# A change to a kernel

A Trainium2 kernel in raw Bass. Each change is traced through the code before it is run; then its result is given, and at the end why.

## The inputs

From the reference program:

~~~python
kernel_name = 'mk_cond_seq_d1_seqx_r2_8b4419'
_drawn_inputs = setup_inputs
def setup_inputs(seed: int=0):
    np.random.seed(seed)
    _w = jnp.asarray
    def _rec_inputs():
        import jax
        import jax.numpy as jnp
        _rk = jax.random.key(seed)
        x = -0.0003929 + 0.9999 * jax.random.normal(jax.random.fold_in(_rk, 1), (4, 1024, 512), jnp.float32)
        _lenS = 1024 - jax.random.randint(jax.random.fold_in(_rk, 7), (4,), 0, max(1, 1024 // 4) + 1, jnp.int32)
        _lenS2 = 1024 - jax.random.randint(jax.random.fold_in(_rk, 8), (4,), 0, max(1, 1024 // 4) + 1, jnp.int32)
        cond_256 = -0.0209273 + 1.04763 * jax.random.normal(jax.random.fold_in(_rk, 11), (4, 128), jnp.float32)
        return (x, cond_256)
    x, cond_256 = _rec_inputs()
    def _L0_cond_setup():
        import jax, jax.numpy as jnp
        import numpy as np
        EPS = 1e-06
        def act_quant(x):
            scale = 127.0 / jnp.clip(jnp.max(jnp.abs(x), axis=-1, keepdims=True), 1e-05, None)
            return jnp.clip(jnp.round(x * scale), -128.0, 127.0) / scale
        def weight_quant(w):
            scale = 1.0 / jnp.clip(jnp.mean(jnp.abs(w)), 1e-05, None)
            return jnp.clip(jnp.round(w * scale), -1.0, 1.0) / scale
        key = jax.random.key(seed)
        k0, k1, k2, k3, k4 = jax.random.split(key, 5)
        B, S, D, FF, C = (4, 2048, 512, 2048, 128)
        return {'x': jax.random.normal(k0, (B, S, D), jnp.float32), 'cond': jax.random.normal(k1, (B, C), jnp.float32), 'norm_w': jax.random.normal(k2, (D, C), jnp.float32) * 0.02, 'up_w': jax.random.normal(k3, (2 * FF, D), jnp.float32) * 0.02, 'down_w': jax.random.normal(k4, (D, FF), jnp.float32) * 0.02}
    _L0_cond_all = _L0_cond_setup()
    _L0_cond_in = {k: v for k, v in _L0_cond_all.items() if k in ('norm_w', 'up_w', 'down_w')}
    del _L0_cond_all
    return {'x': x, 'cond_256': cond_256, 'L0_cond_norm_w': _L0_cond_in['norm_w'], 'L0_cond_up_w': _L0_cond_in['up_w'], 'L0_cond_down_w': _L0_cond_in['down_w']}
def setup_inputs(seed=0):
    import zlib
    import numpy as np
    out = dict(_drawn_inputs(seed))
    spreads = {}
    factors = {}
    for name, (base, spread) in spreads.items():
        noise = np.random.default_rng([zlib.crc32(name.encode()), seed]).standard_normal(out[name].shape)
        drawn = base * np.exp(spread * noise) if base else spread * noise
        out[name] = jnp.asarray(drawn.astype(out[name].dtype))
    for name, factor in factors.items():
        out[name] = (out[name] * factor).astype(out[name].dtype)
    return out
~~~

## The kernel

This version passes the check below. Parts that the changes do not touch are left out, as marked.

~~~python
import math
from contextlib import ExitStack
import concourse.bass as bass
from concourse import mybir
P = 128
ALU = mybir.AluOpType
ACT = mybir.ActivationFunctionType
F32 = mybir.dt.float32
I32 = mybir.dt.int32
FP16 = mybir.dt.float16
BF16 = mybir.dt.bfloat16
AX = mybir.AxisListType
# ... lines 13 to 20 left out
OA21 = -1
OA22, OA11, OA12, OS3, OS1, OS2, OS4 = range(7)
XB11, XT1, XT2, XT3, XB21, XB22, XN4, XB12 = range(8)
NOP = 7
# ... lines 25 to 33 left out
):
    T, D = x_rows.shape
    NB, _, cols = x_cols.shape
    C, B = cond_t.shape
    J = up_t.shape[0]
    KT = D // P
    TB = T // NB
    HB = TB // 2
    TT = TB // P
    WJ = 2 * KT * P
    WO = NOP * 2 * P
    WA = 4 * 2 * P
    WS = 4 * 2 * P
    WL = WA + WS
    PAD = 2 * P
    XO = NOP * 2 * HB
    PER_B = NB // B
    DC = WJ // D
# ... lines 52 to 75 stand in the diff
    def made_at(c, k):
        return made_before(c) + made(c).index(k) + 1
    Q_ORDER = [*range(2, J), 0, 1]
# ... lines 79 to 84 stand in the diff
        def sb(name, shape, dt):
            return ctx.enter_context(nc.sbuf_tensor(name, shape, dt))
        def sem(name):
            return ctx.enter_context(nc.semaphore(name))
        lo_dram = nc.dram_tensor("w_lo_dram", [J, P, WL], FP16, kind="Internal").ap()
        w_hi = sb("w_hi", [P, PAD + J * WO], FP16)
        w_lo = sb("w_lo", [P, LS * WL], FP16)
        w_unscale = sb("w_unscale", [P, J], F32)
        dw = sb("dw", [P, J * D], BF16)
        sums = sb("sums", [P, 2 * WS], F32)
        xt = sb("xt", [P, KT, TB], F32)
        xs = sb("xs", [P, 2, D], F32)
        res = sb("res", [P, 2, D], F32)
        ta = sb("ta", [P, 2, HB], F32)
        tb = sb("tb", [P, 2, HB], F32)
# ... lines 100 to 102 left out
        p5 = sb("p5", [P, 2, HB], F32)
        h = sb("h", [P, (J + 2) * TB], F32)
# ... lines 105 to 114 stand in the diff
                    *[xt[:, k, :] for k in range(KT)]]
        cond_sb = p5[:, 0, 0:B]
# ... lines 117 to 124 left out
        sumsq = sb("sumsq", [P, TT], F32)
        ms = sb("ms", [P, TT], F32)
        rs = sb("rs", [P, TT], F32)
        rs_t = sb("rs_t", [P, TT], F32)
        row_max = sb("row_max", [P, TT], F32)
        row_rec = sb("row_rec", [P, TT], F32)
        row_scale = sb("row_scale", [P, TT], F32)
        dequant = sb("dequant", [P, 2, TT], F32)
        d_sums = sb("d_sums", [P, ND], F32)
        d_sum = sb("d_sum", [P, 1], F32)
        d_one = sb("d_one", [P, 1], F32)
        d_total = sb("d_total", [P, 1], F32)
        d_mean = sb("d_mean", [P, 1], F32)
        d_scale = sb("d_scale", [P, 1], F32)
        ident = sb("ident", [P, P], F32)
        ps_v = ctx.enter_context(nc.psum_tensor("ps_v", [P, NV, TB], F32))
        ps_g = ctx.enter_context(nc.psum_tensor("ps_g", [P, NG, TB], F32))
        ps_y = ctx.enter_context(nc.psum_tensor("ps_y", [P, 2, TB], F32))
# ... lines 143 to 145 left out
        up_loaded = [sem(f"up_loaded{k}") for k in range(RS)]
        sum_loaded = [sem("sum_loaded0"), sem("sum_loaded1")]
        down_sum_loaded = [sem(f"down_sum_loaded{k}") for k in range(4)]
# ... lines 149 to 161 stand in the diff
        cs_scaled = sem("cs_scaled")
        cs_peak = sem("cs_peak")
# ... lines 164 to 170 left out
        s_step = sem("s_step")
        w_hi_ready = sem("w_hi_ready")
# ... lines 173 to 179 stand in the diff
        d_step = sem("d_step")
        d_scale_ready = sem("d_scale_ready")
        d_pass = sem("d_pass")
        dw_ready = sem("dw_ready")
        sumsq_first = sem("sumsq_first")
        sumsq_ready = sem("sumsq_ready")
# ... lines 186 to 189 left out
        t_ready = sem("t_ready")
        x_hi_ready = sem("x_hi_ready")
        x_lo_ready = sem("x_lo_ready")
# ... lines 193 to 198 left out
        val_ready = sem("val_ready")
# ... lines 200 to 212 left out
        q_act_ready = sem("q_act_ready")
        y_ready = sem("y_ready")
# ... lines 215 to 227 stand in the diff
            return {
                XB11: xt[:, 0:2, 0:HB],
                XB12: xt[:, 0:2, HB:TB],
                XT1: ta[:],
                XT2: tb[:],
                XT3: xt[:, 0:2, HB:TB],
                XB21: xt[:, 2:4, 0:HB],
                XB22: xt[:, 2:4, HB:TB],
# ... lines 236 to 254 stand in the diff
            def load_up(j):
                if j >= RS:
                    sp.wait_ge(w_ready, j - RS + 1)
                sp.dma_start(raw[j % RS], up_t[j]).then_inc(up_loaded[j % RS], 16)
            def store_lo(j):
                sp.wait_ge(w_ready, j + 1)
                sp.dma_start(lo_dram[j][:, 0:WA], w_lo[:, (j % LS) * WL:(j % LS) * WL + WA]).then_inc(lo_stored[j % LS], 16)
# ... lines 262 to 268 stand in the diff
                stored, _ = sum_store(k)
                sp.wait_ge(ws_ready, k + 1)
                sp.dma_start(lo_dram[k][:, WA:WL], sum_tile(k)).then_inc(stored, 16)
            def load_lo(n):
                j = n % J
                sp.wait_ge(val_ready, n - LS + 1)
# ... lines 275 to 282 stand in the diff
                        sp.wait_ge(stored, count)
                    sp.dma_start(w_lo[:, at + PAD:at + WL], lo_dram[j][:, PAD:WL]).then_inc(lo_loaded[n % LS], 16)
                else:
# ... lines 286 to 299 stand in the diff
                c, i = divmod(NB * TT - 6 + k, TT)
                sp.dma_start(res_late[k], x_rows[c][:, i * D:(i + 1) * D]).then_inc(late_loaded[k], 16)
            def store_late(k):
                u = NB * TT - 6 + k
                c, i = divmod(u, TT)
                sp.wait_ge(y_done, u + 1)
                sp.dma_start(out[c][:, i * D:(i + 1) * D], res_late[k]).then_inc(late_stored, 16)
            def load_res(c, i):
                u = y_tile(c, i)
                if u >= 2:
                    sp.wait_ge(y_stored[u % 2], 16 * (u // 2))
                else:
                    sp.wait_ge(dw_ready, J)
                sp.dma_start(res[:, u % 2, :], x_rows[c][:, i * D:(i + 1) * D]).then_inc(res_loaded[u % 2], 16)
            def store_y(c, i):
                u = y_tile(c, i)
                sp.wait_ge(y_done, u + 1)
                sp.dma_start(out[c][:, i * D:(i + 1) * D], res[:, u % 2, :]).then_inc(y_stored[u % 2], 16)
            def load_down_sum(k):
                if k >= 4:
# ... lines 320 to 327 stand in the diff
            sp.dma_start(cond_sb, cond_t).then_inc(consts_loaded, 16)
            sp.dma_start(norm_sb, norm_t).then_inc(consts_loaded, 16)
            sp.dma_start(xs_first, x_rows[0]).then_inc(xs_first_loaded, 16)
            load_up(0)
# ... lines 332 to 339 stand in the diff
                    if j + RS < J:
                        load_up(j + RS)
# ... lines 342 to 367 stand in the diff
                    store_y(b - 2, j)
                if b == NB - 1 and j in (4, 5, 6):
                    if j == 4:
                        sp.wait_ge(x_lo_ready, made_before(NB))
# ... lines 372 to 379 left out
            for half in range(2):
                sp.wait_ge(y_done, NB * TT + half)
                sp.dma_start(out[NB - 1][:, (TT - 1) * D + half * D // 2:(TT - 1) * D + (half + 1) * D // 2],
                             res_late[5][:, half * D // 2:(half + 1) * D // 2]).then_inc(late_stored, 16)
            for k in range(2):
                sp.wait_ge(y_stored[k], (NB * TT - 6) // 2 * 16)
            sp.wait_ge(late_stored, 7 * 16)
        @block.tensor
        def _(pe):
            met = set()
            def product(n, op, xop, bank, half, start=False):
                b, j = divmod(n, J)
                if (b, xop) not in met:
                    met.add((b, xop))
                    pe.wait_ge(x_hi_ready, made_at(b, xop))
                    pe.wait_ge(x_lo_ready, made_at(b, xop))
# ... lines 396 to 403 stand in the diff
                    pe.matmul(to, w_hi[:, wh:wh + P], hi, start=start and kt == 0, stop=False, skip_group_check=True)
                    pe.matmul(to, w_hi[:, wh:wh + P], lo, start=False, stop=False, skip_group_check=True)
                    last = pe.matmul(to, w_lo[:, wl:wl + P], hi, start=False, stop=(kt == 1), skip_group_check=True)
                return last
            def direct_first(n):
                b, j = divmod(n, J)
                if b == 0:
# ... lines 411 to 417 stand in the diff
                product(n, OA21, XB12, ps_v[:, n % NV, :], 1)
                if n >= NG:
                    pe.wait_ge(g_ready, n - NG + 1)
                product(n, OA11, XB11, ps_g[:, n % NG, :], 0, start=True)
                product(n, OA11, XB12, ps_g[:, n % NG, :], 1)
            def direct_second(n):
                product(n, OA12, XB21, ps_g[:, n % NG, :], 0)
                product(n, OA12, XB22, ps_g[:, n % NG, :], 1).then_inc(gate_ready, 1)
                product(n, OA22, XB21, ps_v[:, n % NV, :], 0)
                product(n, OA22, XB22, ps_v[:, n % NV, :], 1).then_inc(val_ready, 1)
            def first_pair(n):
                pe.wait_ge(lo_loaded[n % LS], 16 * ((n - J) // LS + 1))
                if n < 3 * J:
                    pe.wait_ge(ws_ready, n % J + 1)
# ... lines 432 to 435 left out
                product(n, OS1, XT1, bank, 1).then_inc(pair_ready, 1)
            def second(n):
                pe.wait_ge(pair_copied, 2 * (sevens(n) + 1))
                product(n, OS2, XT2, ps_v[:, n % NV, :], 0).then_inc(u2_ready, 1)
            def third(n):
                pe.wait_ge(g_seeded, sevens(n) + 1)
                product(n, OS3, XT3, ps_v[:, n % NV, :], 0).then_inc(u3_ready, 1)
            def gates(n):
                bank = ps_g[:, n % NG, :]
                product(n, OA12, XB21, bank, 0)
                product(n, OS4, XB22, bank, 1).then_inc(gate_ready, 1)
            def fourth(n):
                pe.wait_ge(v2_ready, sevens(n) + 1)
                product(n, OA22, XN4, ps_v[:, n % NV, :], 0).then_inc(val_ready, 1)
            def turn(k, column):
                return pe.transpose(ps_y[:, 1, k * P:(k + 1) * P], column.to_broadcast([P, P]), ident[:])
            def turn_peak(j):
# ... lines 453 to 455 left out
                turn(j % 2, peak[:, j % 2:j % 2 + 1]).then_inc(w_rows, 1)
# ... lines 457 to 495 left out
            turn(2, peak[:, 2:3]).then_inc(cs_rows, 1)
# ... lines 497 to 500 left out
            for n in range(NJ + 1):
# ... lines 502 to 505 left out
                elif n < NJ:
# ... lines 507 to 515 left out
                    direct_second(n)
                if b == 0 and j + 2 < J:
# ... lines 518 to 526 stand in the diff
                    if n == spread_rs_at(c):
                        spread_rs(c)
# ... lines 529 to 539 left out
            banks = [ps_v[:, 0, :], ps_v[:, 1, :], ps_v[:, 2, :], ps_g[:, 0, 0:D // 2], ps_g[:, 1, 0:D // 2]]
            def last_down(j, i):
                first, end = (0, D) if i < TT - 1 else (0, D // 2) if i == TT - 1 else (D // 2, D)
# ... lines 543 to 561 left out
        def _(act):
            def copies(n):
                act.wait_ge(pair_ready, sevens(n) + 1)
                act.wait_ge(g_ready, n - NG + 1)
                act.copy(ps_g[:, n % NG, 0:HB], ps_v[:, n % NV, 0:HB]).then_inc(pair_copied, 1)
                if sevens(n) >= 2:
                    act.wait_ge(v2_ready, sevens(n) - 1)
                act.copy(p5[:, sevens(n) % 2, :], ps_v[:, n % NV, HB:TB]).then_inc(pair_copied, 1)
            def gelu(n):
                act.wait_ge(gate_ready, n + 1)
                if n < J:
                    act.wait_ge(w_unscaled, n + 1)
                if n >= 3:
                    act.wait_ge(h_max_ready, n - 2)
                act.activation(g[:, n % 3, :], ps_g[:, n % NG, :], ACT.Gelu,
                               scale=w_unscale[:, n % J:n % J + 1]).then_inc(g_ready, 1)
            def absolute(n):
                b, j = divmod(n, J)
                at = h_home(b, j) * TB
                act.wait_ge(h_ready, n + 1)
                act.activation(g[:, n % 3, :], h[:, at:at + TB], ACT.Abs).then_inc(h_abs_ready, 1)
# ... lines 583 to 595 stand in the diff
                    act.wait_ge(xn_ready, c * KT + 2)
# ... lines 597 to 633 stand in the diff
                act.activation(dw[:, k * D:(k + 1) * D], down_raw[k % 6], ACT.Copy, bias=-ROUND).then_inc(dw_ready, 1)
            square(0, 0)
            square(0, 1)
            weight_bound(0)
            weight_bound(1)
            weight_high(0)
            high(0, XB11)
            high(0, XB12)
            high(0, XB21)
            high(0, XB22)
            for n in range(NJ + 2):
# ... lines 645 to 676 stand in the diff
                if 1 <= b < NB - 1:
                    if j == 2:
                        high(b + 1, XB11)
                        high(b + 1, XT1)
                        high(b + 1, XT2)
                        high(b + 1, XT3)
# ... lines 683 to 700 stand in the diff
                act.activation(h[:, at:at + TB], h[:, at:at + TB], ACT.Copy, bias=ROUND).then_inc(round_step, 1)
                act.wait_ge(round_step, (j + 1) // 2)
# ... lines 703 to 705 left out
        def _(pool):
            pool.memset(ident[:], 0.0).then_inc(ident_ready, 1)
            pool.wait_ge(ident_ready, 1)
            pool.affine_select(out=ident[:], in_=ident[:], compare_op=ALU.not_equal, fill=1.0, base=0,
                               pattern=[[-1, P]], channel_multiplier=1).then_inc(ident_ready, 1)
            def sum_weights(k):
                a21, a22, a11, a12 = [sums[:, (k % 2) * WS + i * 2 * P:(k % 2) * WS + (i + 1) * 2 * P] for i in range(4)]
                pool.wait_ge(sum_loaded[k % 2], (k // 2 + 1) * 16)
                pool.tensor_tensor(a22, a21, a22, ALU.add).then_inc(s_step, 1)
                pool.wait_ge(s_step, 4 * k + 1)
                pool.tensor_tensor(a21, a11, a21, ALU.subtract).then_inc(s_step, 1)
                pool.wait_ge(s_step, 4 * k + 2)
                pool.tensor_tensor(a11, a22, a11, ALU.subtract).then_inc(s_step, 1)
                pool.wait_ge(s_step, 4 * k + 3)
                pool.tensor_tensor(a12, a12, a11, ALU.subtract).then_inc(s_step, 1)
# ... lines 721 to 730 left out
            def quantize_down(k):
                part = down_raw[k % 6]
                pool.wait_ge(down_loaded[k % 6], (k // 6 + 1) * 16)
                pool.tensor_scalar(part, part, d_scale[:], ROUND, ALU.mult, ALU.add).then_inc(d_pass, 1)
                pool.wait_ge(d_pass, 2 * k + 1)
                pool.tensor_scalar(part, part, ROUND + 1.0, ROUND - 1.0, ALU.min, ALU.max).then_inc(d_pass, 1)
# ... lines 737 to 754 stand in the diff
                a, p = peak_all[:, slot:slot + 1], p2[:, slot:slot + 1]
                dve.wait_ge(step, count)
                dve.tensor_scalar(p.bitcast(I32), a.bitcast(I32), EXPONENT, None, ALU.bitwise_and).then_inc(step, 1)
                dve.wait_ge(step, count + 1)
                return dve.tensor_scalar(scale.bitcast(I32), p.bitcast(I32), -1.0,
                                         float((254 << 23) + int(math.log2(top)) * (1 << 23)), ALU.mult, ALU.add)
            def weight_scale(j):
                slot = j % 2
                dve.wait_ge(w_rows, j + 1)
                dve.tensor_reduce(peak_all[:, slot:slot + 1], ps_y[:, 1, slot * P:(slot + 1) * P], AX.X,
# ... lines 765 to 768 left out
            def weight_low(j):
                dve.wait_ge(w_scaled, j + 1)
                dve.wait_ge(w_hi_ready, j + 1)
                if j >= LS:
                    dve.wait_ge(val_ready, j - LS + 1)
                    dve.wait_ge(lo_stored[j % LS], 16 * (j // LS))
                dve.scalar_tensor_tensor(out=w_lo[:, (j % LS) * WL:(j % LS) * WL + WA], in0=raw[j % RS],
                                         scalar=w_scale[:, j:j + 1], in1=w_hi[:, wb(j) - PAD:wb(j) - PAD + WA],
# ... lines 777 to 788 stand in the diff
                                         scalar=w_scale[:, k:k + 1], in1=w_hi[:, wb(k) + WA - PAD:wb(k) + WO],
                                         op0=ALU.mult, op1=ALU.subtract).then_inc(ws_ready, 1)
            def rsqrt(c):
                base = c * RS_STEPS
                if c == 0:
                    dve.wait_ge(sumsq_first, TT)
                else:
                    dve.wait_ge(sumsq_ready, c * TT)
                if c >= 1:
                    dve.wait_ge(rs_rows, c)
                dve.tensor_scalar(ms[:], sumsq[:], 1.0 / D, EPS, ALU.mult, ALU.add).then_inc(rs_step, 1)
# ... lines 800 to 803 left out
                dve.tensor_scalar(rs[:].bitcast(I32), rs_t[:].bitcast(I32), -1.0, float(RSQRT_SEED),
                                  ALU.mult, ALU.add).then_inc(rs_step, 1)
                dve.wait_ge(rs_step, base + 3)
                for k in range(3):
# ... lines 808 to 812 left out
                    last = dve.scalar_tensor_tensor(out=rs[:], in0=rs_t[:], scalar=1.5, in1=rs[:],
                                                    op0=ALU.add, op1=ALU.mult)
# ... lines 815 to 819 left out
            def norm(c, kt):
                dve.wait_ge(rs_rows, c + 1)
                dve.wait_ge(xt_loaded, (c + 1) * 16)
                at = kt * B + c // PER_B
# ... lines 824 to 830 stand in the diff
                elif k == XT2:
                    dve.wait_ge(xn_ready, c * KT + 4)
                    dve.wait_ge(t_ready, before + 1)
# ... lines 834 to 841 stand in the diff
                    dve.wait_ge(t_ready, before + 2)
                    dve.wait_ge(x_lo_ready, made_at(c, XT1))
                    dve.tensor_tensor(ta[:], xt[:, 2:4, 0:HB], tb[:], ALU.subtract).then_inc(t_ready, 1)
            def low(c, k):
                at = x_at(c, k)
                dve.wait_ge(x_hi_ready, made_at(c, k))
                dve.tensor_tensor(x_lo[:, at:at + 2 * HB].rearrange("p (a n) -> p a n", a=2), operand(k),
                                  x_hi[:, at:at + 2 * HB].rearrange("p (a n) -> p a n", a=2),
                                  ALU.subtract).then_inc(x_lo_ready, 1)
            def seed_gate(n):
                dve.wait_ge(u2_ready, sevens(n) + 1)
                dve.tensor_tensor(ps_g[:, n % NG, HB:TB], ps_v[:, n % NV, 0:HB], p5[:, sevens(n) % 2, :],
                                  ALU.add).then_inc(g_seeded, 1)
            def second_val(n):
                dve.wait_ge(u3_ready, sevens(n) + 1)
                dve.tensor_tensor(ps_v[:, n % NV, HB:TB], ps_v[:, n % NV, 0:HB], p5[:, sevens(n) % 2, :],
                                  ALU.add).then_inc(v2_ready, 1)
            def hidden(n):
                b, j = divmod(n, J)
                at = h_home(b, j) * TB
                dve.wait_ge(val_ready, n + 1)
# ... lines 863 to 890 left out
            def row_dequant(b):
                if b == 0:
                    dve.wait_ge(d_step, 5)
# ... lines 894 to 899 left out
            def rounded(b, j, to):
                at = h_home(b, j) * TB
                dve.wait_ge(scaled_ready, b * J + (Q_AT[j] if b < NB - 1 else j) + 1)
                if 1 <= b < NB - 1:
                    dve.wait_ge(y_ready, b * TT)
                dve.tensor_scalar(to[:, j * TB:(j + 1) * TB], h[:, at:at + TB], ROUND, ROUND, ALU.add,
                                  ALU.subtract).then_inc(q_ready, 1)
            def residual(b, i, bank):
# ... lines 908 to 917 left out
                dve.scalar_tensor_tensor(out=tile, in0=bank, scalar=dequant[:, b % 2, i:i + 1],
                                         in1=tile, op0=ALU.mult, op1=ALU.add).then_inc(y_done, 1)
            dve.wait_ge(cs_matmul, 1)
            dve.tensor_scalar(cs_raw, ps_y[:, 0, 0:KT * B], 1.0, None, ALU.add).then_inc(cs_step, 1)
            dve.wait_ge(cs_step, 1)
            dve.tensor_reduce(peak[:, 2:3], cs_raw, AX.X, ALU.max, apply_absolute_value=True).then_inc(cs_peak, 1)
            dve.wait_ge(cs_rows, 1)
            dve.tensor_reduce(peak_all[:, 2:3], ps_y[:, 1, 2 * P:3 * P], AX.X, ALU.max).then_inc(cs_step, 1)
# ... lines 926 to 932 left out
            for i in range(2, TT):
                tile = xs_first[:, i * D:(i + 1) * D]
                dve.wait_ge(xs_first_loaded, 16)
                dve.scalar_tensor_tensor(out=tile, in0=tile, scalar=1.0, in1=tile, op0=ALU.mult, op1=ALU.mult,
                                         accum_out=sumsq[:, i:i + 1]).then_inc(sumsq_first, 1)
# ... lines 938 to 940 left out
            norm(0, 0)
            norm(0, 1)
            weight_low(0)
            low(0, XB11)
            low(0, XB12)
            norm(0, 2)
            norm(0, 3)
            low(0, XB21)
            low(0, XB22)
            for n in range(NJ + 2):
# ... lines 951 to 953 left out
                if b == 0 and j + 1 < J:
                    weight_scale(j + 1)
# ... lines 956 to 966 stand in the diff
                    peak_of(n - 2)
                if b >= 2 and j < 4 and n < NJ:
                    residual(b - 2, j, ps_y[:, j % 2, :])
# ... lines 970 to 974 left out
                    scaled(b - 1, t)
                if n < NJ and in_seven(n):
# ... lines 977 to 1021 stand in the diff
                    dve.wait_ge(d_step, 4)
                    dve.tensor_scalar(d_mean[:], d_total[:], 1.0 / (J * P * D), CLIP, ALU.mult,
                                      ALU.max).then_inc(d_step, 1)
                    dve.wait_ge(d_step, 5)
                    dve.reciprocal(d_scale[:], d_mean[:]).then_inc(d_scale_ready, 1)
# ... lines 1027 to 1033 stand in the diff
                        difference(b + 1, XT1)
                        difference(b + 1, XT2)
                        low(b + 1, XB11)
                        difference(b + 1, XT3)
# ... lines 1038 to 1047 stand in the diff
            residual(NB - 2, 0, ps_y[:, 0, :])
            row_scales(NB - 1)
            row_dequant(NB - 1)
            residual(NB - 2, 1, ps_y[:, 1, :])
# ... lines 1052 to 1055 left out
            residual(NB - 2, 2, ps_y[:, 0, :])
            residual(NB - 2, 3, ps_y[:, 1, :])
            for i in range(TT - 1):
                residual(NB - 1, i, ps_v[:, i, :])
            dve.wait_ge(late_loaded[5], 16)
            for half in range(2):
                cols = slice(half * D // 2, (half + 1) * D // 2)
                dve.wait_ge(y_ready, NB * TT + half)
                dve.scalar_tensor_tensor(out=res_late[5][:, cols], in0=ps_g[:, half, 0:D // 2],
                                         scalar=dequant[:, (NB - 1) % 2, TT - 1:TT], in1=res_late[5][:, cols],
                                         op0=ALU.mult, op1=ALU.add).then_inc(y_done, 1)
def kernel(x, cond_256, L0_cond_norm_w, L0_cond_up_w, L0_cond_down_w):
# ... lines 1068 to 1072 left out
    up, down = _np.asarray(L0_cond_up_w), _np.asarray(L0_cond_down_w)
    S0, S1, D = x.shape
    FF = down.shape[1]
    TB, KT, J = 512, D // 128, FF // 128
# ... lines 1077 to 1095 left out
~~~

## The check

Each version is built for the chip and then run in the instruction-level simulator with its race detector on. The run must end, and the outputs must be finite and agree with the reference within bounds. A version can fail by a data race, a semaphore race, a deadlock, NaN or inf, wrong values, a read of memory that it has not written, or a refusal by the build. The simulator fills memory that was never written with NaN and refuses most reads of bytes that still belong to an earlier tile.

## Change 1, to the kernel above

~~~diff
--- before.py
+++ after.py
@@ -52,24 +52,20 @@
     ND = J // DC
     NJ = NB * J
     LS = 4
-    RS = 3
+    RS = 4
     NV = 3
     NG = 2
     assert C == P and TB == 512 and D == 512 and cols == KT * TB and J == 16 and WJ == DC * D and NB == 8
     x_rows = x_rows.rearrange("(b p i) d -> b p (i d)", p=P, i=TT)
     out = out.rearrange("(b p i) d -> b p (i d)", p=P, i=TT)
-    S_TILES = 10
-    SUM_AT = (3, 5, 6, 8, 9, 11, 12, 14, 17, 19, 31, 32, 35, 36, 39, 40)
-    SUM_EARLY = 8
+    SUM_AT = (24, 25, 26, 27, 28, 30, 31, 32, 33, 35, 36, 37, 38, 39, 40, 41)
     def in_seven(n):
-        return n >= 2 * J or J <= n < J + S_TILES
+        return n >= 2 * J
     def sevens(n):
-        return n - 2 * J + S_TILES if n >= 2 * J else min(max(n - J, 0), S_TILES)
+        return n - 2 * J
     def made(c):
-        if c == 0:
+        if c < 2:
             return (XB11, XB12, XB21, XB22)
-        if c == 1:
-            return (XB11, XB12, XT1, XT2, XT3, XB21, XB22, XN4)
         return (XB11, XT1, XT2, XT3, XB21, XB22, XN4)
     def made_before(c):
         return sum(len(made(k)) for k in range(c))
@@ -79,6 +75,9 @@
     Q_AT = {j: k for k, j in enumerate(Q_ORDER)}
     Q_FIRST = 3
     Q_COUNT = (2, 1, 1) * 4
+    D_AT = 10
+    LOAD_DOWN_AT = (10, 10, 10, 10, 10, 10, 14, 15, 16, 17, 17, 18, 19, 19, 20, 20)
+    LOW_DOWN_AT = (13, 14, 15, 16, 16, 17, 18, 18, 19, 19, 20, 20, 21, 21, 22, 22)
     def h_home(b, j):
         return J + j if j < 2 and b % 2 == 1 else j
     with ExitStack() as ctx:
@@ -105,10 +104,11 @@
         h_max = sb("h_max", [P, TB], F32)
         q = sb("q", [P, J * TB], BF16)
         raw = [q[:, k * 4 * TB:(k + 1) * 4 * TB].bitcast(F32) for k in range(RS)]
-        junk = [q[:, 12 * TB + k * WJ:12 * TB + (k + 1) * WJ] for k in range(2)]
         down_sum_raw = [dw[:, k * 2 * WJ:(k + 1) * 2 * WJ].bitcast(F32) for k in range(4)]
         down_raw = [res[:, 0, :], res[:, 1, :], *[sums[:, k * D:(k + 1) * D] for k in range(4)]]
         xs_first = h[:, 8 * TB:12 * TB]
+        xs_second = h[:, 12 * TB:16 * TB]
+        xs_third = h[:, 16 * TB:18 * TB]
         q_last = w_hi[:, 0:J * TB].bitcast(BF16)
         norm_sb = ta[:].rearrange("p a n -> p (a n)")
         res_late = [ta[:].rearrange("p a n -> p (a n)"), tb[:].rearrange("p a n -> p (a n)"),
@@ -149,13 +149,15 @@
         down_loaded = [sem(f"down_loaded{k}") for k in range(6)]
         xt_loaded = sem("xt_loaded")
         xs_first_loaded = sem("xs_first_loaded")
+        xs_second_loaded = sem("xs_second_loaded")
+        xs_third_loaded = sem("xs_third_loaded")
         xs_loaded = [sem("xs_loaded0"), sem("xs_loaded1")]
         res_loaded = [sem("res_loaded0"), sem("res_loaded1")]
         y_stored = [sem("y_stored0"), sem("y_stored1")]
         late_loaded = [sem(f"late_loaded{k}") for k in range(6)]
         late_stored = sem("late_stored")
         lo_stored = [sem(f"lo_stored{k}") for k in range(LS)]
-        sum_stored = [sem(f"sum_stored{k}") for k in range(LS + 2)]
+        sum_stored = [sem(f"sum_stored{k}") for k in range(2)]
         lo_loaded = [sem(f"lo_loaded{k}") for k in range(LS)]
         cs_matmul = sem("cs_matmul")
         cs_step = sem("cs_step")
@@ -173,7 +175,6 @@
         ws_hi_ready = sem("ws_hi_ready")
         w_ready = sem("w_ready")
         ws_ready = sem("ws_ready")
-        a21_kept = sem("a21_kept")
         d_summed = sem("d_summed")
         d_sum_ready = sem("d_sum_ready")
         d_rows = sem("d_rows")
@@ -215,13 +216,13 @@
         y_done = sem("y_done")
         RS_STEPS = 11
         def spread_rs_at(c):
-            return J // 2 + 1 if c == 1 else (c - 1) * J
+            return {1: 6, 2: J - 1}.get(c, (c - 1) * J)
         def rsqrt_at(c):
-            return {1: 8, 2: 14, 3: J + 12, 4: 2 * J + 15}.get(c, (c - 2) * J + 11)
+            return {1: 5, 2: 14, 3: J + 12, 4: 2 * J + 15}.get(c, (c - 2) * J + 11)
         def squares_at(c, i):
-            return {1: 3, 2: 10, 3: J + 8, 4: 2 * J + 11}.get(c, (c - 2) * J + 6) + i
+            return {1: 1, 2: 9, 3: J + 3, 4: 2 * J + 11}.get(c, (c - 2) * J + 6) + i
         def xs_tile(c, i):
-            return (c - 1) * TT + i
+            return (c - 2) * TT + i - 2
         def y_tile(c, i):
             return c * TT + i
         def operand(k):
@@ -236,19 +237,13 @@
                 XN4: ta[:],
             }[k]
         def x_at(c, k):
-            if k == XB12:
-                return (XT1 if c == 0 else XN4) * 2 * HB
-            return ((c % 2) * NOP + k) * 2 * HB
+            return ((c % 2) * NOP + (XT1 if k == XB12 else k)) * 2 * HB
         def wb(j):
             return PAD + j * WO
         def sum_tile(k):
-            if k < SUM_EARLY:
-                return w_lo[:, (k % LS) * WL + WA:(k % LS + 1) * WL]
             return xs[:, k % 2, :].bitcast(FP16)
         def sum_store(k):
-            if k < SUM_EARLY:
-                return sum_stored[k % LS], 16 * (k // LS + 1)
-            return sum_stored[LS + k % 2], 16 * ((k - SUM_EARLY) // 2 + 1)
+            return sum_stored[k % 2], 16 * (k // 2 + 1)
         block = ctx.enter_context(nc.Block())
         @block.sync
         def _(sp):
@@ -262,7 +257,7 @@
             def load_sum(k):
                 if k >= 2:
                     sp.wait_ge(ws_ready, k - 1)
-                if k >= S_TILES:
+                else:
                     sp.wait_ge(dw_ready, J)
                 sp.dma_start(sums[:, (k % 2) * WS:(k % 2 + 1) * WS], up_t[k]).then_inc(sum_loaded[k % 2], 16)
             def store_sum(k):
@@ -275,8 +270,6 @@
                 at = (n % LS) * WL
                 if n < 3 * J:
                     sp.wait_ge(lo_stored[j % LS], 16 * (j // LS + 1))
-                if n < J + LS:
-                    sp.wait_ge(sum_stored[n % LS], 16 * (SUM_EARLY // LS))
                 if in_seven(n):
                     if n < 3 * J:
                         stored, count = sum_store(j)
@@ -286,14 +279,14 @@
                     sp.dma_start(w_lo[:, at:at + WA], lo_dram[j][:, 0:WA]).then_inc(lo_loaded[n % LS], 16)
             def load_xt(c):
                 if c >= 1:
-                    sp.wait_ge(x_lo_ready, made_before(c) - (1 if c >= 2 else 0))
+                    sp.wait_ge(x_lo_ready, made_before(c) - (1 if c >= 3 else 0))
                 sp.dma_start(xt[:].rearrange("p k n -> p (k n)"), x_cols[c]).then_inc(xt_loaded, 16)
             def load_xs(c, i):
                 t = xs_tile(c, i)
                 if t >= 2:
-                    sp.wait_ge(sumsq_ready, t - 1)
-                if c in (3, 4) and i < 2:
-                    stored, count = sum_store((SUM_EARLY if c == 3 else J - 2) + t % 2)
+                    sp.wait_ge(sumsq_ready, TT + t + 1)
+                if c == 4 and i < 2:
+                    stored, count = sum_store(J - 2 + t % 2)
                     sp.wait_ge(stored, count)
                 sp.dma_start(xs[:, t % 2, :], x_rows[c][:, i * D:(i + 1) * D]).then_inc(xs_loaded[t % 2], 16)
             def load_late(k):
@@ -320,8 +313,8 @@
                     sp.wait_ge(d_summed, k - 3)
                 sp.dma_start(down_sum_raw[k % 4], down_t[:, k * WJ:(k + 1) * WJ]).then_inc(down_sum_loaded[k % 4], 16)
             def load_down(k):
-                if 2 <= k < 6:
-                    sp.wait_ge(ws_ready, S_TILES)
+                if k < 2:
+                    sp.wait_ge(d_summed, ND)
                 if k >= 6:
                     sp.wait_ge(dw_ready, k - 5)
                 sp.dma_start(down_raw[k % 6], down_t[:, k * D:(k + 1) * D]).then_inc(down_loaded[k % 6], 16)
@@ -332,8 +325,8 @@
             load_xt(0)
             load_up(1)
             load_up(2)
-            load_xs(1, 0)
-            load_xs(1, 1)
+            load_up(3)
+            sp.dma_start(xs_second, x_rows[1]).then_inc(xs_second_loaded, 16)
             for n in range(NJ):
                 b, j = divmod(n, J)
                 if b == 0:
@@ -342,26 +335,31 @@
                     store_lo(j)
                     if j == 1:
                         load_xt(1)
-                    if 9 <= j < 13:
-                        load_down_sum(j - 9)
+                    if j == 3:
+                        sp.dma_start(xs_third, x_rows[2][:, 0:2 * D]).then_inc(xs_third_loaded, 16)
+                        load_xs(2, 2)
+                        load_xs(2, 3)
                 for k in range(J):
-                    if n == max(SUM_AT[k] - (3 if k < S_TILES else 2), 0):
+                    if n == SUM_AT[k] - 2:
                         load_sum(k)
                     if n == SUM_AT[k] + 2:
                         store_sum(k)
-                if J - 2 <= n < J + 2:
-                    load_down_sum(n - J + 6)
+                for k in range(ND):
+                    if n == (1 if k < 4 else k - 1):
+                        load_down_sum(k)
                 for k in range(J):
-                    if n == (J + 2 if k < 2 else J + 5 if k < 6 else J + 3 + k // 2):
+                    if n == LOAD_DOWN_AT[k]:
                         load_down(k)
-                if j == 0 and 1 <= b < NB - 1:
+                if n == J - 2:
+                    load_xt(2)
+                if j == 0 and 2 <= b < NB - 1:
                     load_xt(b + 1)
-                for c in range(1, NB):
+                for c in range(3, NB):
                     for i in range(TT):
-                        if xs_tile(c, i) >= 2 and n == squares_at(c, i) - 1:
+                        if n == squares_at(c, i) - 1:
                             load_xs(c, i)
-                if b >= 1 and j in (13, 14):
-                    load_res(b - 1, j - 13)
+                if b >= 1 and j in (14, 15):
+                    load_res(b - 1, j - 14)
                 if b >= 2 and j < 4:
                     if j in (1, 2):
                         load_res(b - 2, j + 1)
@@ -396,8 +394,6 @@
                 to = bank[:, half * HB:(half + 1) * HB]
                 for kt in range(2):
                     wh = wb(j) + (op * 2 + kt) * P
-                    if n == J + S_TILES and op == OA21:
-                        wh = kt * P
                     wl = (n % LS) * WL + PAD + (op * 2 + kt) * P
                     xa = x_at(b, xop) + kt * HB
                     hi, lo = x_hi[:, xa:xa + HB], x_lo[:, xa:xa + HB]
@@ -411,7 +407,6 @@
                     pe.wait_ge(w_ready, j + 1)
                 else:
                     pe.wait_ge(lo_loaded[n % LS], 16 * ((n - J) // LS + 1))
-                    pe.wait_ge(a21_kept, 1)
                 if n >= NV:
                     pe.wait_ge(h_ready, n - NV + 1)
                 product(n, OA21, XB11, ps_v[:, n % NV, :], 0, start=True)
@@ -518,9 +513,9 @@
                     turn_peak(j + 2)
                 if n == NJ:
                     break
-                if n == J + 3:
+                if n == D_AT:
                     pe.wait_ge(d_sum_ready, 1)
-                    turn(3, d_sum[:]).then_inc(d_rows, 1)
+                    pe.transpose(ps_y[:, 0, 0:P], d_sum[:].to_broadcast([P, P]), ident[:]).then_inc(d_rows, 1)
                 if 1 <= b and j == 2:
                     spread_scale(b - 1)
                 for c in range(1, NB):
@@ -583,13 +578,20 @@
             def square(c, i):
                 if i == 0 and c >= 1:
                     act.wait_ge(rs_ready, c)
+                done = sumsq_first if c == 0 else sumsq_ready
                 if c == 0:
                     act.wait_ge(xs_first_loaded, 16)
-                    tile, done = xs_first[:, i * D:(i + 1) * D], sumsq_first
+                    tile = xs_first[:, i * D:(i + 1) * D]
+                elif c == 1:
+                    act.wait_ge(xs_second_loaded, 16)
+                    tile = xs_second[:, i * D:(i + 1) * D]
+                elif c == 2 and i < 2:
+                    act.wait_ge(xs_third_loaded, 16)
+                    tile = xs_third[:, i * D:(i + 1) * D]
                 else:
                     t = xs_tile(c, i)
                     act.wait_ge(xs_loaded[t % 2], 16 * (t // 2 + 1))
-                    tile, done = xs[:, t % 2, :], sumsq_ready
+                    tile = xs[:, t % 2, :]
                 act.activation(tile, tile, ACT.Square, accum_out=sumsq[:, i:i + 1]).then_inc(done, 1)
             def high(c, k):
                 if k in (XB11, XB12):
@@ -597,37 +599,31 @@
                 elif k in (XB21, XB22):
                     act.wait_ge(xn_ready, c * KT + 4)
                 else:
-                    act.wait_ge(t_ready, (c - 1) * 4 + {XT1: 1, XT2: 2, XT3: 3, XN4: 4}[k])
+                    act.wait_ge(t_ready, (c - 2) * 4 + {XT1: 1, XT2: 2, XT3: 3, XN4: 4}[k])
                 if c >= 2:
-                    act.wait_ge(val_ready, 2 * J if (c, k) == (2, XN4) else (c - 1) * J)
+                    act.wait_ge(val_ready, (c - 1) * J)
                 at = x_at(c, k)
                 act.copy(x_hi[:, at:at + 2 * HB].rearrange("p (a n) -> p a n", a=2), operand(k)).then_inc(x_hi_ready, 1)
             def weight_bound(j):
                 act.wait_ge(up_loaded[j % RS], (j // RS + 1) * 16)
                 if j >= 2:
                     act.wait_ge(w_rows, j - 1)
-                act.activation(junk[j % 2], raw[j % RS], ACT.Abs,
+                act.activation(w_hi[:, wb(j) - PAD:wb(j) - PAD + WA].bitcast(BF16), raw[j % RS], ACT.Abs,
                                accum_out=peak[:, j % 2:j % 2 + 1]).then_inc(w_peak, 1)
             def weight_high(j):
                 act.wait_ge(w_scaled, j + 1)
                 act.activation(w_hi[:, wb(j) - PAD:wb(j) - PAD + WA], raw[j % RS], ACT.Copy,
                                scale=w_scale[:, j:j + 1]).then_inc(w_hi_ready, 1)
-            def keep_a21():
-                act.wait_ge(val_ready, 1)
-                act.wait_ge(w_hi_ready, S_TILES + 1)
-                act.copy(w_hi[:, 0:PAD], w_hi[:, wb(S_TILES) - PAD:wb(S_TILES)]).then_inc(a21_kept, 1)
             def sum_high(k):
-                if k == S_TILES - 1:
-                    act.wait_ge(a21_kept, 1)
                 act.wait_ge(s_step, 4 * (k + 1))
-                act.wait_ge(val_ready, k + 2 if k < S_TILES else J + min(k + 2, J))
+                act.wait_ge(val_ready, J + min(k + 2, J))
                 act.activation(w_hi[:, wb(k) + WA - PAD:wb(k) + WO], sums[:, (k % 2) * WS:(k % 2 + 1) * WS], ACT.Copy,
                                scale=w_scale[:, k:k + 1]).then_inc(ws_hi_ready, 1)
             def sum_down(k):
                 act.wait_ge(down_sum_loaded[k % 4], (k // 4 + 1) * 16)
                 if k >= 2:
                     act.wait_ge(d_summed, k - 1)
-                act.activation(junk[k % 2], down_sum_raw[k % 4], ACT.Abs,
+                act.activation(res[:, k % 2, :].bitcast(BF16), down_sum_raw[k % 4], ACT.Abs,
                                accum_out=d_sums[:, k:k + 1]).then_inc(d_summed, 1)
             def low_down(k):
                 act.wait_ge(d_pass, 2 * k + 2)
@@ -645,32 +641,24 @@
                 b, j = divmod(n, J)
                 if n < NJ and in_seven(n):
                     copies(n)
-                if b == 0 and n >= 1:
-                    gelu(n - 1)
+                if b == 0:
+                    if j + 1 < J:
+                        weight_high(j + 1)
+                    if j + 2 < J:
+                        weight_bound(j + 2)
+                    if n >= 1:
+                        gelu(n - 1)
                 if n >= 2:
                     absolute(n - 2)
                 if 1 <= n < NJ + 1 and b >= 1:
                     gelu(n - 1)
                 if b == 0:
-                    if j + 1 < J:
-                        weight_high(j + 1)
-                    if j + 2 < J:
-                        weight_bound(j + 2)
-                    if j == 12:
+                    if j == 9:
                         high(1, XB11)
                         high(1, XB12)
-                        high(1, XT1)
-                        high(1, XT2)
-                    if j == 13:
-                        high(1, XT3)
+                    if j == 10:
                         high(1, XB21)
-                    if j == 14:
                         high(1, XB22)
-                        high(1, XN4)
-                if n == 2 * J:
-                    high(2, XN4)
-                if n == J:
-                    keep_a21()
                 for k in range(J):
                     if n == SUM_AT[k]:
                         sum_high(k)
@@ -683,18 +671,16 @@
                     if j == 3:
                         high(b + 1, XB21)
                         high(b + 1, XB22)
-                        if b >= 2:
-                            high(b + 1, XN4)
+                        high(b + 1, XN4)
                 for c in range(1, NB):
                     for i in range(TT):
                         if n == squares_at(c, i):
                             square(c, i)
-                if J + 5 <= n < J + 13:
-                    low_down(2 * (n - J - 5))
-                    low_down(2 * (n - J - 5) + 1)
-                if J - 2 <= n < J + 2:
-                    sum_down(2 * (n - J + 2))
-                    sum_down(2 * (n - J + 2) + 1)
+                if 1 <= n < 1 + ND:
+                    sum_down(n - 1)
+                for k in range(J):
+                    if n == LOW_DOWN_AT[k]:
+                        low_down(k)
             for j in range(1, J, 2):
                 at = h_home(NB - 1, j) * TB
                 act.wait_ge(scaled_ready, (NB - 1) * J + j + 1)
@@ -737,18 +723,19 @@
             weight_clamp(0)
             weight_clamp(1)
             weight_unscale(0)
-            for n in range(SUM_AT[-1]):
+            for n in range(J):
                 if n + 1 < J:
                     weight_unscale(n + 1)
                 if n + 2 < J:
                     weight_clamp(n + 2)
-                for k in range(J):
-                    if n + 1 == SUM_AT[k]:
-                        sum_weights(k)
-                if n == J + 4:
+                if n == D_AT + 1:
                     pool.wait_ge(d_scale_ready, 1)
-                    for k in range(J):
-                        quantize_down(k)
+                if D_AT + 1 <= n:
+                    quantize_down(n - D_AT - 1)
+            for k in range(J - D_AT - 1, J):
+                quantize_down(k)
+            for k in range(J):
+                sum_weights(k)
         @block.vector
         def _(dve):
             def power_of_two(slot, step, count, top, scale):
@@ -777,12 +764,8 @@
                                          op0=ALU.mult, op1=ALU.subtract).then_inc(w_ready, 1)
             def sum_low(k):
                 dve.wait_ge(ws_hi_ready, k + 1)
-                if LS <= k < SUM_EARLY:
-                    stored, count = sum_store(k - LS)
-                    dve.wait_ge(stored, count)
-                if k >= SUM_EARLY:
-                    dve.wait_ge(sumsq_ready, 2 * TT if k < S_TILES else 3 * TT)
-                if k >= SUM_EARLY + 2:
+                dve.wait_ge(sumsq_ready, 3 * TT)
+                if k >= 2:
                     stored, count = sum_store(k - 2)
                     dve.wait_ge(stored, count)
                 dve.scalar_tensor_tensor(out=sum_tile(k), in0=sums[:, (k % 2) * WS:(k % 2 + 1) * WS],
@@ -824,7 +807,7 @@
                 dve.scalar_tensor_tensor(out=xt[:, kt, :], in0=xt[:, kt, :], scalar=cs[:, at:at + 1], in1=ps_m[:],
                                          op0=ALU.mult, op1=ALU.mult).then_inc(xn_ready, 1)
             def difference(c, k):
-                before = (c - 1) * 4
+                before = (c - 2) * 4
                 if k == XT1:
                     dve.wait_ge(xn_ready, c * KT + 2)
                     dve.tensor_tensor(ta[:], xt[:, 0:2, HB:TB], xt[:, 0:2, 0:HB], ALU.subtract).then_inc(t_ready, 1)
@@ -834,8 +817,6 @@
                     dve.tensor_tensor(tb[:], xt[:, 2:4, HB:TB], ta[:], ALU.subtract).then_inc(t_ready, 1)
                 elif k == XT3:
                     dve.wait_ge(t_ready, before + 1)
-                    if c == 1:
-                        dve.wait_ge(x_lo_ready, made_at(c, XB12))
                     dve.tensor_tensor(xt[:, 0:2, HB:TB], xt[:, 2:4, HB:TB], xt[:, 0:2, HB:TB],
                                       ALU.subtract).then_inc(t_ready, 1)
                 else:
@@ -956,11 +937,20 @@
                 if n >= 2:
                     hidden(n - 2)
                 if b == 0:
-                    for k in range(J):
-                        if n == SUM_AT[k] + 1:
-                            sum_low(k)
                     if j + 1 < J:
                         weight_low(j + 1)
+                    if j == 7:
+                        norm(1, 0)
+                        norm(1, 1)
+                    if j == 8:
+                        norm(1, 2)
+                        norm(1, 3)
+                    if j == 10:
+                        low(1, XB11)
+                        low(1, XB12)
+                    if j == 11:
+                        low(1, XB21)
+                        low(1, XB22)
                 if 1 <= n < NJ + 1 and in_seven(n - 1):
                     second_val(n - 1)
                 if n >= 2:
@@ -977,45 +967,20 @@
                     seed_gate(n)
                 for t in tiles:
                     rounded(b - 1, t, q)
-                if b == 0:
-                    if j == 10:
-                        norm(1, 0)
-                        norm(1, 1)
-                    if j == 11:
-                        norm(1, 2)
-                        norm(1, 3)
-                    if j == 12:
-                        difference(1, XT1)
-                        difference(1, XT2)
-                        low(1, XB11)
-                        low(1, XB12)
-                    if j == 13:
-                        difference(1, XT3)
-                        low(1, XT1)
-                    if j == 14:
-                        difference(1, XN4)
-                        low(1, XT2)
-                        low(1, XT3)
-                    if j == 15:
-                        low(1, XB21)
-                        low(1, XB22)
-                        low(1, XN4)
-                if n == 2 * J:
-                    low(2, XN4)
                 for k in range(J):
-                    if b >= 1 and n == SUM_AT[k] + 1:
+                    if n == SUM_AT[k] + 1:
                         sum_low(k)
-                if b == 1 and j == 2:
+                if n == D_AT:
                     dve.wait_ge(d_summed, ND)
                     dve.tensor_reduce(d_sum[:], d_sums[:], AX.X, ALU.add).then_inc(d_sum_ready, 1)
-                if b == 1 and j == 4:
+                if n == D_AT + 1:
                     dve.wait_ge(d_rows, 1)
-                    dve.tensor_copy(d_one[:], ps_y[:, 1, 3 * P:3 * P + 1]).then_inc(d_step, 1)
+                    dve.tensor_copy(d_one[:], ps_y[:, 0, 0:1]).then_inc(d_step, 1)
                     dve.wait_ge(d_step, 1)
-                    dve.tensor_scalar(ps_y[:, 1, 3 * P:4 * P], ps_y[:, 1, 3 * P:4 * P], d_one[:], None,
+                    dve.tensor_scalar(ps_y[:, 0, 0:P], ps_y[:, 0, 0:P], d_one[:], None,
                                       ALU.subtract).then_inc(d_step, 1)
                     dve.wait_ge(d_step, 2)
-                    dve.tensor_reduce(d_total[:], ps_y[:, 1, 3 * P:4 * P], AX.X, ALU.add).then_inc(d_step, 1)
+                    dve.tensor_reduce(d_total[:], ps_y[:, 0, 0:P], AX.X, ALU.add).then_inc(d_step, 1)
                     dve.wait_ge(d_step, 3)
                     dve.scalar_tensor_tensor(out=d_total[:], in0=d_one[:], scalar=float(P), in1=d_total[:],
                                              op0=ALU.mult, op1=ALU.add).then_inc(d_step, 1)
@@ -1027,7 +992,7 @@
                 if 1 <= b < NB and j == 5:
                     row_dequant(b - 1)
                 if 1 <= b < NB - 1:
-                    if j == 1:
+                    if j == (0 if b == 1 else 1):
                         for kt in range(KT):
                             norm(b + 1, kt)
                     if j == 2:
@@ -1038,10 +1003,8 @@
                         low(b + 1, XT1)
                         difference(b + 1, XN4)
                     if j == 15:
-                        for k in (XT2, XT3, XB21, XB22):
+                        for k in (XT2, XT3, XB21, XB22, XN4):
                             low(b + 1, k)
-                        if b >= 2:
-                            low(b + 1, XN4)
                 for c in range(1, NB):
                     if n == rsqrt_at(c):
                         rsqrt(c)
~~~

### Trace

1. The hunks, in order.
- RS goes 3→4 (`raw` in `q`, `up_loaded`). `SUM_AT` becomes 24..41. `in_seven` and `sevens` start at 2J. `made(1)` becomes four operands. D_AT and the LOAD_DOWN_AT and LOW_DOWN_AT tables are new.
- `junk` goes. `xs_second` and `xs_third` alias `h`, with two new semaphores. `sum_stored` shrinks to two and `a21_kept` goes.
- The rs, squares and `xs_tile` schedules, `x_at`, `sum_tile` and `sum_store` change.
- SP: waits of `load_sum`, `load_lo`, `load_xt`, `load_xs` and `load_down`, and the loop positions.
- PE: `keep_a21` special cases go; `d_sum` is transposed into ps_y bank 0 at n=10.
- ACT: squares, highs, junk targets, order in batch 0, sum_down and low_down positions.
- Pool: quantizing first, then all `sum_weights`.
- DVE: `sum_low` waits, norm/low of chunk 1, the d_step chain, norm(2) at n=16.

2. Sizes. WJ=1024, WO=1792, WA=1024. `raw[3]` is q[12TB:16TB] and q has 16TB columns, so it fits exactly; its former tenant `junk` is gone. The new target `w_hi[:, wb(j) - PAD:wb(j) - PAD + WA].bitcast(BF16)` has 1024 2-byte elements against 1024 inputs. `res[:, k % 2, :].bitcast(BF16)` is 512 fp32, hence 1024 bf16. `h` has 18TB columns, and `xs_third` ends at 18TB. No SBUF tensor grows.

3. Does the Abs junk hit live weights? Bound j writes [1792j, 1792j+1024), and direct matmuls of tile j-1 read up to 1792(j-1)+1024. They are disjoint. weight_high(j) rewrites the region after `act.wait_ge(w_scaled, j + 1)`, which descends from that bound's peak. Closed.

4. `raw` ring. load_up(4) waits w_ready 1, and weight_low(0) follows w_hi_ready 1, so both readers are done. load_up(15) waits w_ready 12. In ACT iteration j, weight_high(j+1) needs DVE weight_scale(j+1) in iteration j, whose w_rows comes from PE iteration j-1. PE j-1 needs gelu(j-3), from ACT j-2. No cycle.

5. `xs_second` at h[12TB:16TB]: squares at ACT 1..4. rsqrt(1) at DVE 5 waits sumsq_ready 4, and hidden(12) writes at DVE 14. `xs_third` at h[16TB:18TB]: squares at 9,10. rsqrt(2) at DVE 14 waits 8, and hidden(16) writes h[16TB] at DVE 18. Both ordered.

6. `xs` ring. Tile 0 is (2,2) and its square brings sumsq_ready to 7. Tile 2 waits TT+2+1=7. Tile 6, (4,0), waits 11; tile 4 is (3,2), the eleventh square. The formula matches. sum_low waits 12, meaning square(3,3), before writing xs. load_xs(4,0) at SP 42 waits for the store of sum 14, issued at SP 42 earlier in the loop body; (4,1) at 43 waits for sum 15, stored at 43.

7. rs chain. rsqrt(1) at DVE 5 gives spread_rs(1) at PE 6, then norm(1,·) at DVE 7,8 and high(1) at ACT 9,10. low(1) follows at DVE 10,11. load_xt(2) at SP 14 waits x_lo_ready 8. rsqrt(2) at DVE 14 gives PE 15, then norm(2) at DVE 16. The body of spread_rs is left out. The increments in low(1) and high(1) follow XB11,XB12,XB21,XB22, the order of `made(1)`. For chunk 2 the lows run XB11,XT1,XT2,XT3,XB21,XB22,XN4, also matching.

8. load_xt(3) waits made_before(3)-1=14. The excepted operand is XN4 in `ta`, outside xt, and it is last. t_ready bases: c=2 gives 0, and no difference(1,·) remains. Could XT3 of chunk 2 destroy a wanted XB12? made(2) has none. x_hi slots of parity 0 are rewritten after val_ready 16. Closed.

9. Down sums. ND=8. sum_down(0..7) run at ACT 1..8. load_down_sum(4) at SP 3 waits d_summed 1, and (7) at SP 6 waits 4. All precede their readers. DVE 10 waits 8 and reduces. PE 10 transposes into ps_y bank 0 while turn_peak uses bank 1. The Trainium skill makes a PE write beside a DVE access to one bank × quadrant an error. Here DVE waits d_rows before its first read, PE waited d_sum_ready after cs_raw was read, and DVE's in-place subtraction is followed by d_step waits. The later down products depend on DVE's q_ready. Closed for the printed lines.

10. Pool at n=11 issues unscale(12) and clamp(13), then waits d_scale_ready from DVE 11. DVE 11 needs clamp(12), from Pool 10. No cycle. gelu(15) needs unscale(15) at Pool 14, behind quantize_down(2), whose load was at SP 10.

11. Down loads. load_down(0,1) into res wait d_summed 8, so junk is finished. Loads 2..5 use `sums`, unused until then. Load 6 at SP 14 waits low_down(0), ACT 13; load 10 at 17 waits low(4), ACT 16; load 15 at 20 waits low(9), ACT 19. low(15) at ACT 22 releases load_sum(0) at SP 22. low_down(0) overwrites dw[0:D], the old down_sum_raw[0]; it waits d_pass, which descends from d_summed 8. Closed.

12. Sum loop. Could SP waiting on ws_ready block its own stores? n=26: k=0 stores first, then load_sum(4) waits ws 3, sum_low(2) at DVE 27, which needs store 0: issued. n=31: load 8 waits sum_low(6), DVE 32, needing store 4, SP 30. n=35: load 11 waits sum_low(9), DVE 36, needing store 7, SP 34. n=39: store 11 precedes load 15, which waits sum_low(13), DVE 40, needing store 11. No cycle here.

13. DVE 32 also runs residual(0,0); load_res(0,0) is at SP 30. DVE 34 needs load_res(0,2), SP 33, ahead of the wait at SP 34. seed_gate(40) precedes sum_low(13) and needs lo_loaded for n=40 while SP sits in iteration 39. The call site of load_lo is left out. The printed ring of four permits a lead of several trips, and a lead of two suffices. Stores 9..15 at SP 37..43 suit loads of n=41..47 even with a lead of four. PE 40 needs ws_ready 9, DVE 34; PE 47 needs 16, DVE 42. Both are met without waiting on themselves.

14. sum_high(k) writes [1792k+1024, 1792k+2048), which covers A21 of tile k+1. Its wait is val_ready J+k+2, direct tile J+k+1 finished; for k=15 it is 2J. Batch 2 does not use OA21. Removing the kept copy is therefore sound. `sums` slots are reloaded after ws_ready k-1, which follows both readers.

15. load_lo loses its sum_stored wait. Sum tiles no longer live in w_lo, so that reader is gone. The wait on lo_stored 16 at j=0 names store 0, not store 12, which last read slot 0. The old sum_stored count (early sum stores, the one in slot 0 issued at SP 11) did not name store 12 either. The printed lines leave the pair store_lo(12)/load_lo(16) separated only by w_ready 13, val_ready 13 and one queue. The Trainium skill says a queue does not order completion, so this stays a residual doubt, but no protection of it was removed.

16. Semaphore reuse: store k+2 on sum_stored[k%2] waits ws_ready k+3, and sum_low(k+2) waited for store k, so counts are not mixed.

17. No certain fault was found. The riskiest new access is sum_high over the next tile's A21, closed by `act.wait_ge(val_ready, J + min(k + 2, J))`; next is SP's wait at load_sum, closed by the store-before-load order in step 12. The remaining doubts are the unseen load_lo call and step 15. The forecast is a pass.

Verdict before the run: it passes the check (chance of passing: 80 in 100).

### Result

The version passed the check. It also gave the right result on a Trainium2 chip.

## Why change 1 passed

A near version failed with a data race:

~~~text
RaceCondition: Single-core race (core 0)
READ(xs) without proper synchronization with prior op WRITE(xs) that updates xs_loaded0 to 48, but this READ only waited on xs_loaded0 >= 32. Both are SDMA packets (numbered per (queue, engine) ring, over the whole run, in the order their producers registered them): prior is packets on HWDGE queue of SP (qSPDynamicHW) engines 0,1,2,3,4,5,6,7,8,9,10,11,12,13,14,15 (#84 on engine 0); current is packets on HWDGE queue of SP (qSPDynamicHW) engines 0,1,2,3,4,5,6,7,8,9,10,11,12,13,14,15 (#86 on engine 0): same ring (engine 0), but no packet from #84 up to (not including) #86 carries DMB, and a bit o [cut]
[cut]
~~~

From that version to this one:

~~~diff
--- before.py
+++ after.py
@@ -221,5 +221,5 @@
             return {1: 5, 2: 14, 3: J + 12, 4: 2 * J + 15}.get(c, (c - 2) * J + 11)
         def squares_at(c, i):
-            return {1: 1, 2: 9, 3: J + 8, 4: 2 * J + 11}.get(c, (c - 2) * J + 6) + i
+            return {1: 1, 2: 9, 3: J + 3, 4: 2 * J + 11}.get(c, (c - 2) * J + 6) + i
         def xs_tile(c, i):
             return (c - 2) * TT + i - 2
@@ -765,5 +765,5 @@
             def sum_low(k):
                 dve.wait_ge(ws_hi_ready, k + 1)
-                dve.wait_ge(sumsq_ready, 2 * TT if k < 2 else 3 * TT)
+                dve.wait_ge(sumsq_ready, 3 * TT)
                 if k >= 2:
                     stored, count = sum_store(k - 2)
~~~

The easiest place to break is `xs`, which holds both late `x_rows` tiles and the sum tiles `xs[:, k % 2, :].bitcast(FP16)`. Chunk 3 uses tiles 2 to 5, so slot 0 receives tiles 0, 2 and 4. The third load, tile 4 = (3,2), brings `xs_loaded0` to 48.

In the near version `squares_at` put chunk 3 at trips 24 to 27. The load of (3,2) was then issued at SP trip 25, and `store_sum(0)` at trip 26. `sum_low(0)`, at DVE trip 25, waited only `2 * TT` = 8, the end of chunk 2. Nothing ordered the sum tile after tile 4. The message fits: an SDMA read of `xs` follows a write that takes `xs_loaded0` to 48, with only 32 waited for. The reader is likely `store_sum(0)`, since the message names no source line. The rule is from the message and the Trainium skill's DMA page: one ring does not make a later DMA's read safe after an earlier DMA's write.

Here the chunk 3 squares run at 19 to 22, and `dve.wait_ge(sumsq_ready, 3 * TT)` requires 12. The eleventh square waited for `xs_loaded0` 48, so load, square, sum and store form a chain. Moving the squares earlier puts them before the stricter wait at DVE trip 25.

The trace in hindsight. The forecast was right. Step 6 decided it: tile 4 is (3,2), the eleventh square, and `sum_low` waits 12 before writing `xs`. That is the ordering the near version lacked, although step 17 ranked `sum_high` as the riskiest access.

Step 15's doubt about `store_lo(12)` and `load_lo(16)` is incomplete: the same DMA page says an earlier descriptor on one queue of one DMA engine has finished reading when a later one completes. The simulator accepted that pair, and the chip run gave right results without proving that order.

Steps 13 and 15 rested on left-out lines for `load_lo`, and step 7 on the `spread_rs` body; the pass settles the deadlock doubt there.

To carry over. When one buffer passes from input loads to computed tiles, list the last load of each slot and check that the first computed write waits for that load's consumer, not for an earlier chunk's count. When the loads' schedule moves, recount that wait, because sharing a DMA ring does not order a later read after an earlier write.
